# A change to a kernel

A Trainium2 kernel in raw Bass. Each change is traced through the code before it is run; then its result is given, and at the end why.

## The inputs

From the reference program:

~~~python
kernel_name = 'mk_lm_tower_d1_tok_ids512_r4_56e98f'
~~~

The reference program's inputs, by name, type and shape:

~~~text
x: int32 [128, 128]
L0_tok_conv_w: float32 [128, 8000, 3]
L0_attn_ln_g: float32 [128]
L0_attn_ln_b: float32 [128]
L0_attn_Wh: float32 [128, 512]
L0_attn_bh: float32 [512]
L0_attn_Wqk: float32 [128, 128]
L0_attn_bqk: float32 [128]
L0_attn_gamma: float32 [2, 128]
L0_attn_beta: float32 [2, 128]
L0_attn_Wo: float32 [256, 128]
L0_attn_bo: float32 [128]
L0_ffn_ln1_g: float32 [128]
L0_ffn_ln1_b: float32 [128]
L0_ffn_wq: float32 [128, 128]
L0_ffn_wk: float32 [128, 128]
L0_ffn_wv: float32 [128, 128]
L0_ffn_wo: float32 [128, 128]
L0_ffn_ln2_g: float32 [128]
L0_ffn_ln2_b: float32 [128]
L0_ffn_wr: float32 [128, 64]
L0_ffn_w1: float32 [64, 128, 512]
L0_ffn_b1: float32 [64, 512]
L0_ffn_w2: float32 [64, 512, 128]
L0_ffn_b2: float32 [64, 128]
~~~

## The kernel

This version passes the check below. Parts that the changes do not touch are left out, as marked.

~~~python
from contextlib import ExitStack
import numpy as np
import concourse.bass as bass
from concourse import mybir
F32 = mybir.dt.float32
BF16 = mybir.dt.bfloat16
I32 = mybir.dt.int32
U32 = mybir.dt.uint32
ALU = mybir.AluOpType
ACT = mybir.ActivationFunctionType
AX = mybir.AxisListType.X
P = 128
VOCAB = 8000
TAPS = 3
SEQS = 128
G = 4
GROUPS = SEQS // G
N = G * P
HEADS = 8
DH = P // HEADS
E = 64
FF = 512
FC = FF // P
TOKENS = SEQS * P
CAP = 2 * (TOKENS * 2 // E)
SLOTS = E * CAP
ROW = 132
EPS = 1e-5
BACK_PART = 2048
BACK_PARTS = TOKENS * 2 // BACK_PART
NOWHERE = 1 << 24
(C_LNG, C_LNB, C_BQK, C_GA0, C_GA1, C_BE0, C_BE1, C_BG0, C_BG1,
 C_L1G, C_L1B, C_L2G, C_L2B) = range(13)
NVEC = 13
def after(eng, sem, value):
    if not isinstance(value, int) or value > 0:
        eng.wait_ge(sem, value)
def pipelined(eng, body, lag, pairs_from=2):
    for i in range(2 * pairs_from):
        body(i, i // 2, i % 2, lambda l, i=i: 0 <= i - l)
    with eng.Fori(pairs_from, GROUPS // 2) as pair:
        for parity in range(2):
            body(pair * 2 + parity, pair, parity, lambda l: True)
    for i in range(GROUPS, GROUPS + lag):
        body(i, i // 2, i % 2, lambda l, i=i: i - l < GROUPS)
def settle(eng, s):
    eng.sem_inc(s.settled, 1)
class Shared:
    pass
def constants(nc, ctx, s, ins):
    def sb(name, shape, dt=F32):
        return ctx.enter_context(nc.sbuf_tensor(name, shape, dt))
# ... lines 53 to 56 left out
    s.counts = sb("counts", [1, E], I32)
    s.expo = sb("expo", [P, 2 * G])
    const_ready = s.const_ready = ctx.enter_context(nc.semaphore("const_ready"))
    s.settled = ctx.enter_context(nc.semaphore("settled"))
    vec_loaded = ctx.enter_context(nc.semaphore("vec_loaded"))
    with nc.Block() as block:
        @block.sync
        def _(sp):
            sp.dma_start(s.vec[:], ins["vecs"]).then_inc(vec_loaded, 16)
            sp.wait_ge(vec_loaded, 16)
        @block.gpsimd
        def _(pool):
            nc.gpsimd.memset(s.ident[:], 1.0).then_inc(const_ready, 1)
            nc.gpsimd.memset(s.expo[:], -0.5).then_inc(const_ready, 1)
            pool.wait_ge(const_ready, 2)
            nc.gpsimd.affine_select(out=s.ident[:], in_=s.ident[:], compare_op=ALU.is_equal, fill=0.0,
                                    base=0, pattern=[[-1, P]], channel_multiplier=1).then_inc(const_ready, 1)
            pool.wait_ge(const_ready, 3)
def phase1(nc, s, ins):
    with ExitStack() as ctx:
        def sb(name, shape, dt=F32):
            return ctx.enter_context(nc.sbuf_tensor("a_" + name, shape, dt))
        def sem(name):
            return ctx.enter_context(nc.semaphore("a_" + name))
# ... lines 81 to 109 left out
        bank = [ctx.enter_context(nc.psum_tensor(f"a_bank{i}", [P, 512], F32)) for i in range(8)]
# ... lines 111 to 121 left out
        LOADS = 6
        PAIR0 = 3
        with nc.Block() as block:
# ... lines 125 to 139 left out
            def _(pool):
# ... lines 141 to 147 left out
                def body(i, pair, par, on):
                    if on(0):
# ... lines 150 to 155 left out
                        for t in range(G):
                            nc.gpsimd.indirect_dma_start(
                                emb[par][:, t, :], None, ins["table"],
                                bass.IndirectOffsetOnAxis(ap=idx[par][:, t:t + 1], axis=0),
                                bounds_check=VOCAB - 1, oob_is_err=False).then_inc(emb_in[par], 16)
                    if on(1):
                        g, b = i - 1, 1 - par
                        pool.wait_ge(mv_done, G * g + G)
                        after(pool, n_done, g - 1)
                        settle(pool, s)
                        nc.gpsimd.tensor_scalar(ve[:, 0, :], mv[b][:, :, 1], EPS, None, ALU.add).then_inc(ve_done, 1)
                        nc.gpsimd.tensor_scalar(ve[:, 1, :], mv[b][:, :, 1], 1.0 + EPS, EPS * EPS,
                                                ALU.mult, ALU.add).then_inc(ve_done, 1)
                        pool.wait_ge(ve_done, 2 * g + 2)
                        settle(pool, s)
# ... lines 171 to 177 left out
                        nc.gpsimd.tensor_tensor(s.h[:, bass.ds(g * G, G), :], u[:], hb[:],
                                                ALU.add).then_inc(hu_done, 1)
                pipelined(pool, body, 1)
            @block.tensor
            def _(pe):
                pe.wait_ge(loaded, 16 * LOADS)
                pe.wait_ge(shift_made, 4)
                def body(i, pair, par, on):
# ... lines 186 to 204 left out
                    if on(2):
                        pe.wait_ge(nt_done, g + 1)
                        after(pe, vb_done, 2 * g)
                        nc.tensor.matmul(b_x[:], wqk[:], nt[b][:], start=True, stop=True).then_inc(z_ps, 1)
                        nc.tensor.matmul(b_y[:], wh[:, 2 * P:3 * P], nt[b][:], start=True, stop=True).then_inc(g_ps, 1)
                    if on(3):
                        pe.wait_ge(qk_done, 2 * w + 2)
# ... lines 212 to 216 left out
                    if on(2):
                        pe.wait_ge(z_done, g + 1)
                        nc.tensor.matmul(b_x[:], wh[:, 3 * P:4 * P], nt[b][:], start=True, stop=True).then_inc(g_ps, 1)
                    if on(4):
                        pe.wait_ge(vg_done, 2 * x + 2)
# ... lines 222 to 235 left out
                    if on(0):
# ... lines 237 to 239 left out
                        nc.tensor.matmul(b_conv[:], up[:], emb[par][:, :, 2 * P:3 * P], start=False,
                                         stop=True).then_inc(conv_done, 1)
                pipelined(pe, body, 4, PAIR0)
            @block.scalar
# ... lines 244 to 268 left out
            def _(dve):
# ... lines 270 to 273 left out
                def body(i, pair, par, on):
# ... lines 275 to 277 left out
                    if on(2):
                        dve.wait_ge(nt_ps, g + 1)
                        after(dve, v_ps, 2 * (g - 1))
                        nc.vector.tensor_scalar(nt[b][:], b_n[:], s.vec[:, C_LNG:C_LNG + 1], s.vec[:, C_LNB:C_LNB + 1],
                                                ALU.mult, ALU.add).then_inc(nt_done, 1)
                    if on(4):
                        after(dve, o_ps, x)
# ... lines 285 to 287 left out
                    if on(2):
                        dve.wait_ge(z_done, g + 1)
                        after(dve, sim_ps, g - 1)
                        for dst, ga, be in ((q, C_GA0, C_BE0), (k, C_GA1, C_BE1)):
                            nc.vector.tensor_scalar(dst[b][:], z[b][:], s.vec[:, ga:ga + 1], s.vec[:, be:be + 1],
                                                    ALU.mult, ALU.add).then_inc(qk_done, 1)
                    if on(3):
                        dve.wait_ge(sim_ps, w + 1)
                        after(dve, at_done, w)
                        nc.vector.tensor_scalar(r[:], b_s[:], 0.0, 1.0 / P, ALU.max, ALU.mult).then_inc(r_done, 1)
                    if on(1):
# ... lines 299 to 310 left out
                        nc.vector.tensor_tensor(hb[:], h0[d][:], bo[:].rearrange("p (t n) -> p t n", t=1).to_broadcast([P, G, P]),
                                                ALU.add).then_inc(hb_done, 1)
                    if on(4):
                        dve.wait_ge(o_ps, x + 1)
                        dve.wait_ge(hu_done, x + 1)
                        hs = s.h[:, bass.ds(x * G, G), :]
                        nc.vector.tensor_tensor(hs, b_o[:].rearrange("p (t n) -> p t n", t=G), hs,
                                                ALU.add).then_inc(h1_done, 1)
                    if on(2):
                        for half, bk in enumerate((b_y, b_x)):
                            dve.wait_ge(v_ps, 2 * g + 1 + half)
                            after(dve, v_done, 2 * (g - 1) + 1 + half)
                            nc.vector.tensor_tensor(
                                vpre[:, 2 * half:2 * half + 2, :], bk[:].rearrange("p (j n) -> p j n", j=2),
                                bv[:].rearrange("p (j n) -> p j n", j=1).to_broadcast([P, 2, 2 * P]),
                                ALU.add).then_inc(vb_done, 1)
                    if on(0):
                        dve.wait_ge(conv_done, i + 1)
                        after(dve, n_done, i - 1)
                        after(dve, hb_done, i - 1)
                        nc.vector.tensor_tensor(h0[par][:], b_conv[:].rearrange("p (t n) -> p t n", t=G),
                                                emb[par][:, :, P:2 * P], ALU.add).then_inc(h0_done, 1)
                        dve.wait_ge(h0_done, i + 1)
                        after(dve, mv_done, G * i)
# ... lines 335 to 342 left out
def quads(eng, body, lag, first=3):
    for i in range(4 * first):
        body(i, i // 4, i % 4, lambda l, i=i: 0 <= i - l)
    with eng.Fori(first, GROUPS // 4) as quad:
        for ph in range(4):
            body(quad * 4 + ph, quad, ph, lambda l: True)
    for i in range(GROUPS, GROUPS + lag):
        body(i, i // 4, i % 4, lambda l, i=i: i - l < GROUPS)
def phase2(nc, s, ins):
    with ExitStack() as ctx:
        def sb(name, shape, dt=F32):
            return ctx.enter_context(nc.sbuf_tensor("b_" + name, shape, dt))
        def several(name, shape, dt=F32, count=2):
            return [sb(f"{name}{i}", shape, dt) for i in range(count)]
        def sem(name):
            return ctx.enter_context(nc.semaphore("b_" + name))
        def bank(name, cols=512):
            return ctx.enter_context(nc.psum_tensor("b_" + name, [P, cols], F32))
# ... lines 361 to 364 left out
        lane32 = sb("lane32", [P, 1], I32)
        lane_f = sb("lane_f", [P, 1])
        side = sb("side", [P, 4])
        iota_e = sb("iota_e", [P, E], I32)
        iota_f = sb("iota_f", [P, E])
        payload = sb("payload", [P, SEQS, 2], I32)
        before_f = sb("before_f", [P, P])
        before = sb("before", [P, P], BF16)
        ones = sb("ones", [P, P], BF16)
        one_row = sb("one_row", [1, P])
        bn = sb("bn", [P, G, 6])
        mv = several("mv", [P, G, 2])
        ve = sb("ve", [P, 2, G])
        nm = sb("nm", [P, G])
        rs = several("rs", [P, 4, G])
        n = several("n", [P, G, P])
        nn = several("nn", [P, G, P], count=4)
        xt = sb("xt", [P, N])
        q = several("q", [P, N])
# ... lines 384 to 396 left out
        nm2 = sb("nm2", [P, G])
        rs2 = several("rs2", [P, 2, G])
        rows = several("rows", [P, G, 2, ROW], count=4)
        x2t = sb("x2t", [P, N])
        lg = sb("lg", [P, G, E])
        top = sb("top", [P, G, 8])
        topi = sb("topi", [P, G, 8], U32)
        ixf = sb("ixf", [P, G, 2])
        oh = sb("oh", [P, G * 2, E], BF16)
        base = sb("base", [1, E])
        pm = sb("pm", [P, G * 2, E])
        pos = sb("pos", [P, G * 2])
        slot = sb("slot", [P, G * 2])
        sidx = several("sidx", [P, G * 2], I32)
        gap = sb("gap", [P, SEQS])
        far = sb("far", [P, SEQS * 2])
        egap = sb("egap", [P, SEQS])
        kept = sb("kept", [P, SEQS, 2])
        gsum = sb("gsum", [P, SEQS])
        p_s = bank("s", 2048)
        p_v, p_m, b_x, b_y = bank("v"), bank("m"), bank("x"), bank("y")
        loaded, made, sided, filled = sem("loaded"), sem("made"), sem("sided"), sem("filled")
        bn_done, mv_done, ve_done, pow_done, rs_done = sem("bn"), sem("mv"), sem("ve"), sem("pow"), sem("rs")
        n_done, nn_done, nt_ps, xt_done = sem("n"), sem("nn"), sem("nt_ps"), sem("xt")
        q_ps, q_done, k_ps, k_done, v_ps, v_done = (sem(x) for x in ("q_ps", "q", "k_ps", "k", "v_ps", "v"))
        s_ps, mx_done, mt_ps, qa_done, st_ps, ex_done = (sem(x) for x in ("s_ps", "mx", "mt_ps", "qa", "st_ps", "ex"))
        pv_ps, u_done, ta_ps, rd_done, att_done = (sem(x) for x in ("pv_ps", "u", "ta_ps", "rd", "att"))
        at_ps, at_done, wo_ps, xa_done, sum_done = (sem(x) for x in ("at_ps", "at", "wo_ps", "xa", "sum"))
        bn2_done, mv2_done, ve2_done, pow2_done, rs2_done = (sem(x) for x in ("bn2", "mv2", "ve2", "pow2", "rs2"))
        n2_done, rows_done, x2_ps, x2_done, lg_ps, lg_done = (
            sem(x) for x in ("n2", "rows", "x2_ps", "x2", "lg_ps", "lg"))
        top_done, topi_done, ixf_done, gap_done, oh_done = (sem(x) for x in ("top", "topi", "ixf", "gap", "oh"))
        cum_ps, pm_done, pos_done, spot_done, slot_done = (sem(x) for x in ("cum_ps", "pm", "pos", "spot", "slot"))
        egap_done, gate_done, counted, zeros_made, zeroed = (
            sem(x) for x in ("egap", "gate", "counted", "zeros_made", "zeroed"))
        scattered = [sem(f"scattered{i}") for i in range(4)]
        LOADS = 5
        LAG = 8
        SCATTERS = 2 * G
        M_EVEN, M_ODD, ONE_EVEN, ONE_ODD = range(4)
        def pair_cols(r, half):
            return slice(r * 512 + half * 256, r * 512 + half * 256 + 256)
        with nc.Block() as block:
            @block.sync
            def _(sp):
                for dst, src in ((wq, "wq"), (wk, "wk"), (wv, "wv"), (wo, "wo"), (wr, "wr")):
                    sp.dma_start(dst[:], ins[src]).then_inc(loaded, 16)
                sp.wait_ge(loaded, 16 * LOADS)
                sp.wait_ge(zeros_made, 1)
                with sp.Fori(0, BACK_PARTS) as part:
                    sp.wait_ge(wo_ps, (part + 1) * (GROUPS // BACK_PARTS))
                    sp.dma_start(ins["back_parts"][bass.ds(part * P, P)], zeros[:]).then_inc(zeroed, 16)
                sp.wait_ge(zeroed, 16 * BACK_PARTS)
            @block.gpsimd
            def _(pool):
                made_n = [0]
                def make(ins_):
                    ins_.then_inc(made, 1)
                    made_n[0] += 1
                nc_g = nc.gpsimd
                make(nc_g.iota(lane[:], pattern=[[1, 1]], base=0, channel_multiplier=1))
                make(nc_g.memset(before_f[:], 1.0))
                make(nc_g.memset(ones[:], 1.0))
                make(nc_g.memset(one_row[:], 1.0))
                make(nc_g.iota(iota_e[:], pattern=[[1, E]], base=0, channel_multiplier=0))
                make(nc_g.iota(payload[:].rearrange("p s k -> p (s k)"), pattern=[[2 * P, SEQS], [1, 2]], base=0,
                               channel_multiplier=2))
                for b in range(4):
                    make(nc_g.memset(rows[b][:], 0.0))
                for b in range(2):
                    make(nc_g.memset(vone[b][:], 1.0))
                make(nc_g.memset(mxp[:], 0.0))
                make(nc_g.memset(base[:], 0.0))
# ... lines 470 to 477 left out
                def body(i, quad, ph, on):
# ... lines 479 to 481 left out
                    if on(8):
                        pool.wait_ge(slot_done, z + 1)
                        pool.wait_ge(rows_done, 2 * z + 2)
                        settle(pool, s)
                        for t in range(G):
                            for kk in range(2):
                                nc_g.indirect_dma_start(
                                    ins["slots"],
                                    bass.IndirectOffsetOnAxis(ap=sidx[d8 % 2][:, 2 * t + kk:2 * t + kk + 1], axis=0),
                                    rows[d8][:, t, kk, :], None, bounds_check=SLOTS - 1,
                                    oob_is_err=False).then_inc(scattered[d8], 16)
                    if on(6):
                        pool.wait_ge(n2_done, r + 1)
                        settle(pool, s)
                        nc_g.tensor_copy(rows[d6][:, :, 1, 0:P], rows[d6][:, :, 0, 0:P]).then_inc(rows_done, 1)
                        nc_g.tensor_copy(rows[d6][:, :, :, P:P + 1].bitcast(I32).rearrange("p t k a -> p t (k a)"),
                                         payload[:, bass.ds(r * G, G), :]).then_inc(rows_done, 1)
                    if on(0):
# ... lines 500 to 504 left out
                        settle(pool, s)
                        nc_g.tensor_scalar(ve[:, 0, :], mv[b][:, :, 1], EPS, None, ALU.add).then_inc(ve_done, 1)
                        nc_g.tensor_scalar(ve[:, 1, :], mv[b][:, :, 1], 1.0 + EPS, EPS * EPS,
                                           ALU.mult, ALU.add).then_inc(ve_done, 1)
                        nc_g.tensor_scalar(nm[:], mv[b][:, :, 0], -1.0, None, ALU.mult).then_inc(ve_done, 1)
                        pool.wait_ge(ve_done, 3 * i + 3)
                        settle(pool, s)
# ... lines 512 to 518 left out
                    if on(5):
                        pool.wait_ge(xa_done, f + 1)
                        settle(pool, s)
                        hs = s.h[:, bass.ds(f * G, G), :]
                        nc_g.tensor_tensor(hs, xa[c5][:], hs, ALU.add).then_inc(sum_done, 1)
                        pool.wait_ge(mv2_done, G * f + G)
                        after(pool, rs2_done, f)
                        after(pool, n2_done, f - 1)
                        settle(pool, s)
                        nc_g.tensor_scalar(ve2[:], mv2[c5][:, :, 1], EPS, None, ALU.add).then_inc(ve2_done, 1)
                        nc_g.tensor_scalar(nm2[:], mv2[c5][:, :, 0], -1.0, None, ALU.mult).then_inc(ve2_done, 1)
                        pool.wait_ge(ve2_done, 2 * f + 2)
                        settle(pool, s)
                        nc_g.tensor_tensor(rs2[c5][:, 0, :], ve2[:], s.expo[:, 0:G], ALU.pow).then_inc(pow2_done, 1)
                        pool.wait_ge(pow2_done, f + 1)
                        settle(pool, s)
                        nc_g.tensor_tensor(rs2[c5][:, 1, :], rs2[c5][:, 0, :], nm2[:], ALU.mult).then_inc(rs2_done, 1)
                quads(pool, body, LAG)
                for b in range(4):
                    pool.wait_ge(scattered[b], 16 * SCATTERS * (GROUPS // 4))
            @block.tensor
            def _(pe):
                pe.wait_ge(loaded, 16 * LOADS)
                pe.wait_ge(made, s.made2)
                def body(i, quad, ph, on):
# ... lines 544 to 549 left out
                    def scores(h):
                        pair = 2 * w + h
                        pe.wait_ge(q_done, w + 1)
                        pe.wait_ge(k_done, 2 * w + 2)
                        after(pe, ex_done, pair - 1)
                        for half in range(2):
                            t = 2 * h + half
                            for r4 in range(4):
                                lane4 = slice(32 * r4, 32 * r4 + 32)
                                last = nc.tensor.matmul(p_s[:, pair_cols(r4, half)], q[c][lane4, t * P:(t + 1) * P],
                                                        kp[c][lane4, :, t * P:(t + 1) * P], start=True, stop=True)
                        last.then_inc(s_ps, 1)
                    def turned_scores(grp, buf, h, newest):
                        pair = 2 * grp + h
                        pe.wait_ge(mx_done, newest)
                        pe.wait_ge(qa_done, pair + 1)
                        for half in range(2):
                            t = 2 * h + half
                            for eo in range(2):
                                for r4 in range(4):
                                    lane4 = slice(32 * r4, 32 * r4 + 32)
                                    at = r4 * 512 + (2 * half + eo) * P
                                    last = nc.tensor.matmul(p_s[:, at:at + P], kp[buf][lane4, eo, t * P:(t + 1) * P],
                                                            qa[h][lane4, 2 * half + eo, :], start=True, stop=True)
                        last.then_inc(st_ps, 1)
                    def turn_max(h):
                        pair = 2 * w + h
                        pe.wait_ge(mx_done, pair + 1)
                        after(pe, att_done, pair - 2)
                        for k4 in range(4):
                            at = k4 * P + 16 * (k4 % 2)
                            last = nc.tensor.transpose(p_m[:, k4 * P:(k4 + 1) * P], mxp[:, at:at + P], s.ident[:])
                        last.then_inc(mt_ps, 1)
                    def weigh(h):
                        pair = 2 * x + h
                        pe.wait_ge(ex_done, pair + 1)
                        pe.wait_ge(v_done, x + 1)
                        after(pe, u_done, pair)
                        for half in range(2):
                            for eo in range(2):
                                k4 = 2 * half + eo
                                for r4 in range(4):
                                    last = nc.tensor.matmul(p_v[32 * r4:32 * r4 + 32, k4 * P:(k4 + 1) * P],
                                                            vone[d][:, 2 * h + half, 2 * r4 + eo, :], et[h][:, r4, k4, :],
                                                            start=True, stop=True)
                        last.then_inc(pv_ps, 1)
                    def turn_out(h):
                        pair = 2 * x + h
                        pe.wait_ge(u_done, pair + 1)
                        if on(3):
                            pe.wait_ge(qa_done, pair + 3)
                        else:
                            after(pe, att_done, pair)
                        for k4 in range(4):
                            last = nc.tensor.transpose(p_m[:, k4 * P:(k4 + 1) * P], uu[h][:, k4 * P:(k4 + 1) * P], s.ident[:])
                        last.then_inc(ta_ps, 1)
# ... lines 606 to 612 left out
                        last.then_inc(nt_ps, 1)
                    if on(5):
                        pe.wait_ge(att_done, 2 * f + 2)
                        after(pe, lg_done, r)
                        for t in range(G):
                            last = nc.tensor.transpose(b_y[:, t * P:(t + 1) * P], att[e][:, t, :], s.ident[:])
                        last.then_inc(at_ps, 1)
                    if on(4):
                        if on(7):
                            pe.wait_ge(pm_done, 2 * o)
                        weigh(0)
                        turned_scores(x, d, 1, 2 * x + 3 if on(3) else 2 * x + 2)
                    if on(3):
                        turn_max(0)
                    if on(5):
                        pe.wait_ge(at_done, f + 1)
                        for t in range(G):
                            last = nc.tensor.matmul(b_y[:, t * P:(t + 1) * P], att_t[:, t * P:(t + 1) * P], wo[:],
                                                    start=True, stop=True)
                        last.then_inc(wo_ps, 1)
                    if on(2):
                        pe.wait_ge(xt_done, g + 1)
                        nc.tensor.matmul(b_x[:], wq[:], xt[:], start=True, stop=True).then_inc(q_ps, 1)
                    if on(4):
                        turn_out(0)
                    if on(3):
                        scores(1)
                    if on(7):
                        pe.wait_ge(oh_done, o + 1)
                        after(pe, pm_done, 2 * o)
                        if on(4):
                            pe.wait_ge(u_done, 2 * x + 1)
                        by_rank = oh[:].rearrange("p (t k) e -> p k t e", k=2)
                        for kk in range(2):
                            nc.tensor.matmul(p_v[:, 0:G * E], before[:], by_rank[:, kk], start=(kk == 0), stop=False,
                                             skip_group_check=True)
                        for t in range(G):
                            for kk in range(2):
                                nc.tensor.matmul(
                                    p_v[:, (t + 1) * E:(G + 1) * E].rearrange("p (t e) -> p t e", e=E), ones[:],
                                    by_rank[:, kk, t:t + 1, :].to_broadcast([P, G - t, E]), start=False, stop=False,
                                    skip_group_check=True)
                        nc.tensor.matmul(p_v[:, 0:(G + 1) * E].rearrange("p (t e) -> p t e", e=E), one_row[:],
                                         base[:].rearrange("p (a e) -> p a e", a=1).to_broadcast([1, G + 1, E]),
                                         start=False, stop=True, skip_group_check=True).then_inc(cum_ps, 1)
                    if on(2):
                        pe.wait_ge(q_done, g + 1)
                        nc.tensor.matmul(b_x[:], wk[:], xt[:], start=True, stop=True).then_inc(k_ps, 1)
                    if on(6):
                        pe.wait_ge(n2_done, r + 1)
                        if on(5):
                            pe.wait_ge(xa_done, f + 1)
                        after(pe, lg_done, r)
                        for t in range(G):
                            last = nc.tensor.transpose(b_y[:, t * P:(t + 1) * P], rows[d6][:, t, 0, 0:P], s.ident[:])
                        last.then_inc(x2_ps, 1)
                    if on(3):
                        turned_scores(w, c, 0, 2 * w + 2)
                    if on(4):
                        if on(7):
                            pe.wait_ge(pm_done, 2 * o + 2)
                        weigh(1)
                    if on(3):
                        turn_max(1)
                    if on(2):
                        pe.wait_ge(k_done, 2 * g + 2)
                        for t in range(G):
                            last = nc.tensor.matmul(b_x[:, t * P:(t + 1) * P], xt[:, t * P:(t + 1) * P], wv[:],
                                                    start=True, stop=True)
                        last.then_inc(v_ps, 1)
# ... lines 683 to 692 left out
            def _(act):
                act.wait_ge(made, s.made2)
                act.wait_ge(sided, 6)
                def body(i, quad, ph, on):
# ... lines 697 to 702 left out
                    def exps(grp, h):
                        pair = 2 * grp + h
                        act.wait_ge(st_ps, pair + 1)
                        after(act, pv_ps, pair - 1)
                        nc.scalar.activation(et[h][:].rearrange("p a k n -> p (a k n)"), p_s[:], ACT.Exp).then_inc(ex_done, 1)
                    def unload(h):
                        pair = 2 * x + h
                        act.wait_ge(pv_ps, pair + 1)
                        after(act, ta_ps, pair - 1)
                        nc.scalar.copy(uu[h][:], p_v[:]).then_inc(u_done, 1)
                    if on(2):
                        act.wait_ge(nt_ps, g + 1)
# ... lines 715 to 779 left out
                quads(act, body, LAG - 1)
                act.wait_ge(gap_done, GROUPS)
                nc.scalar.activation(egap[:], gap[:], ACT.Exp).then_inc(egap_done, 1)
            @block.vector
            def _(dve):
                V = nc.vector
# ... lines 786 to 795 left out
                def stats(src, bnb, mvb, bn_sem, mv_sem, k0):
                    after(dve, mv_sem, G * k0)
                    settle(dve, s)
                    for t in range(G):
                        V.bn_stats(bnb[:, t, :], src(t)).then_inc(bn_sem, 1)
                    for t in range(G):
                        dve.wait_ge(bn_sem, G * k0 + t + 1)
                        settle(dve, s)
                        V.bn_aggr(mvb[:, t, :], bnb[:, t, :]).then_inc(mv_sem, 1)
                def body(i, quad, ph, on):
# ... lines 806 to 809 left out
                    def maxes(h):
                        pair = 2 * w + h
                        dve.wait_ge(s_ps, pair + 1)
                        after(dve, mt_ps, pair)
                        V.tensor_reduce(mxp[:, 16:16 + 4 * P].rearrange("p (k r z) -> p r k z", k=4, z=32)[:, :, :, 0],
                                        p_s[:].rearrange("p (r k j) -> p r k j", r=4, k=4), AX, ALU.max,
                                        negate=True).then_inc(mx_done, 1)
                    def lower(h):
                        pair = 2 * w + h
                        dve.wait_ge(mt_ps, pair + 1)
                        after(dve, st_ps, pair - 1)
                        V.tensor_tensor(qa[h][:].rearrange("p (s e) n -> p s e n", e=2),
                                        p_m[:].rearrange("p (s e n) -> p s e n", s=2, e=2),
                                        q[c][:, 2 * h * P:2 * h * P + 2 * P].rearrange("p (s e n) -> p s e n", s=2, e=1)
                                        .to_broadcast([P, 2, 2, P]), ALU.add).then_inc(qa_done, 1)
                    def normalise(h):
                        pair = 2 * x + h
                        dve.wait_ge(ta_ps, pair + 1)
                        after(dve, at_ps, x - 1)
                        out4 = p_m[:].rearrange("p (k r z) -> p k r z", k=4, z=32)
                        V.reciprocal(rd[:], out4[:, :, :, DH]).then_inc(rd_done, 1)
                        dve.wait_ge(rd_done, pair + 1)
                        V.tensor_tensor(att[d][:, 2 * h:2 * h + 2, :].rearrange("p t (e r z) -> p (t e) r z", e=2, z=DH),
                                        out4[:, :, :, 0:DH],
                                        rd[:].rearrange("p k (r z) -> p k r z", z=1).to_broadcast([P, 4, 4, DH]),
                                        ALU.mult).then_inc(att_done, 1)
# ... lines 836 to 859 left out
                    if on(5):
# ... lines 861 to 864 left out
                        V.tensor_tensor(xa[e][:], b_y[:].rearrange("p (t n) -> p t n", t=G), nn[(ph - 5) % 4][:],
                                        ALU.add).then_inc(xa_done, 1)
                    if on(4):
                        normalise(0)
                    if on(0):
                        after(dve, rs_done, i - 1)
                        settle(dve, s)
                        stats(lambda t: s.h[:, bass.ds(i * G + t, 1), :].rearrange("p a n -> p (a n)"), bn, mv[ph % 2],
                              bn_done, mv_done, i)
                    if on(3):
                        maxes(1)
                    if on(7):
                        dve.wait_ge(cum_ps, o + 1)
                        V.tensor_tensor(
                            pm[:].rearrange("p (t k) e -> p t k e", k=2),
                            p_v[:, 0:G * E].rearrange("p (t a e) -> p t a e", a=1, e=E).to_broadcast([P, G, 2, E]),
                            oh[:].rearrange("p (t k) e -> p t k e", k=2), ALU.mult).then_inc(pm_done, 1)
                        V.tensor_copy(base[:], p_v[0:1, G * E:(G + 1) * E]).then_inc(pm_done, 1)
                        dve.wait_ge(pm_done, 2 * o + 1)
                        V.tensor_reduce(pos[:], pm[:], AX, ALU.add).then_inc(pos_done, 1)
                        dve.wait_ge(pos_done, o + 1)
                        V.scalar_tensor_tensor(slot[:], ixf[:].rearrange("p t k -> p (t k)"), float(CAP), pos[:],
                                               ALU.mult, ALU.add).then_inc(spot_done, 1)
                        V.tensor_scalar(far[:, bass.ds(o * 2 * G, 2 * G)], pos[:], float(CAP), float(NOWHERE),
                                        ALU.is_ge, ALU.mult).then_inc(spot_done, 1)
                        dve.wait_ge(spot_done, 2 * o + 2)
                        if on(9):
                            dve.wait_ge(scattered[(ph - 9) % 4], (quad + (ph - 9) // 4 + 1) * (16 * SCATTERS))
                        V.tensor_tensor(sidx[(ph - 7) % 2][:], slot[:], far[:, bass.ds(o * 2 * G, 2 * G)],
                                        ALU.add).then_inc(slot_done, 1)
                    if on(5):
                        dve.wait_ge(xa_done, f + 1)
                        after(dve, rs2_done, f - 1)
                        settle(dve, s)
                        stats(lambda t: xa[e][:, t, :], bn2, mv2[e], bn2_done, mv2_done, f)
                    if on(3):
                        lower(1)
                    if on(4):
                        normalise(1)
                quads(dve, body, LAG - 1)
                dve.wait_ge(pm_done, 2 * GROUPS)
                V.tensor_copy(s.counts[:], base[:]).then_inc(counted, 1)
                dve.wait_ge(slot_done, GROUPS)
                V.tensor_scalar(kept[:].rearrange("p s k -> p (s k)"), far[:], 0.0, None, ALU.is_equal).then_inc(gate_done, 1)
                dve.wait_ge(egap_done, 1)
                V.tensor_scalar(gsum[:], egap[:], 1.0, None, ALU.add).then_inc(gate_done, 1)
                dve.wait_ge(gate_done, 2)
                V.reciprocal(gsum[:], gsum[:]).then_inc(gate_done, 1)
                dve.wait_ge(gate_done, 3)
                V.tensor_tensor(s.gates[:, :, 0], gsum[:], kept[:, :, 0], ALU.mult).then_inc(gate_done, 1)
                V.tensor_tensor(egap[:], gsum[:], egap[:], ALU.mult).then_inc(gate_done, 1)
                dve.wait_ge(gate_done, 5)
                V.tensor_tensor(s.gates[:, :, 1], egap[:], kept[:, :, 1], ALU.mult).then_inc(gate_done, 1)
                dve.wait_ge(gate_done, 6)
                dve.wait_ge(counted, 1)
def phase3(nc, s, ins):
    UNIT = ((0, 1), (1, 1), (2, 2), (4, 4))
    NU = len(UNIT)
    BUFS = 4
    assert sum(n for _, n in UNIT) * P == CAP
    with ExitStack() as ctx:
        def sb(name, shape, dt=F32):
            return ctx.enter_context(nc.sbuf_tensor("c_" + name, shape, dt))
        def sem(name):
            return ctx.enter_context(nc.semaphore("c_" + name))
# ... lines 930 to 936 left out
        p_x, p_y = ([ctx.enter_context(nc.psum_tensor(f"c_{x}{i}", [P, 512], F32)) for i in range(2)] for x in ("px", "py"))
        p_h = [ctx.enter_context(nc.psum_tensor(f"c_ph{i}", [P, 512], F32)) for i in range(FC)]
# ... lines 939 to 947 left out
            def step(i, quad, ph, on):
                if on(0):
                    eng.load(regs[ph], s.counts[0:1, bass.ds(i, 1)])
                body(i, quad, ph, on, lambda l: regs[(ph - l) % 4])
# ... lines 952 to 971 left out
        def counting(eng, done, e, steps=1):
            def skipped(u):
                eng.wait_ge(done, (e * NU + u) * steps)
                eng.sem_inc(done, (NU - u) * steps)
            return skipped
        with nc.Block() as block:
# ... lines 978 to 983 left out
                    def load(u):
                        first, n = UNIT[u]
                        sp.dma_start(xin[ph][:, first:first + n, :],
                                     ins["slots"][bass.ds(e * CAP + first * P, n * P)].rearrange("(p t) n -> p t n", t=n)
                                     ).then_inc(x_loaded[ph][u], 16)
                    def skipped(u):
                        for v in range(u, NU):
                            sp.sem_inc(x_loaded[ph][v], 16)
# ... lines 992 to 998 left out
            def _(pe):
                def body(i, quad, ph, on, count):
                    def turn(u):
                        e, b = i, ph
                        first, n = UNIT[u]
                        pe.wait_ge(x_loaded[b][u], 16 * quad + 16)
                        after(pe, xt_done, NU * e + u - 1)
                        for t in range(n):
                            last = nc.tensor.transpose(p_x[u % 2][:, t * P:(t + 1) * P], xin[b][:, first + t, 0:P], s.ident[:])
                        last.then_inc(x_ps, 1)
                    def layer1(u):
# ... lines 1010 to 1016 left out
                        for ch in range(FC):
                            if u > 0:
                                pe.wait_ge(ht_done, FC * (NU * e + u - 1) + ch + 1)
                            nc.tensor.matmul(p_h[ch][:, 0:n * P], w12[b][:, 0:FF].rearrange("p (f c) -> p c f", c=FC)[:, ch, :],
                                             xt[b % 2][:, cols], start=True, stop=True).then_inc(h_ps, 1)
                    def layer2(u):
                        e, b = i - 2, (ph - 2) % 4
                        first, n = UNIT[u]
                        pe.wait_ge(ht_done, FC * (NU * e + u) + FC)
                        after(pe, y_done, NU * e + u - 1)
                        for t in range(n):
                            for ch in range(FC):
                                last = nc.tensor.matmul(p_y[u % 2][:, t * P:(t + 1) * P],
                                                        ht[b % 2][:, ch, (first + t) * P:(first + t + 1) * P],
                                                        w12[b][:, FF + ch * P:FF + (ch + 1) * P], start=(ch == 0), stop=(ch == FC - 1))
                        last.then_inc(y_ps, 1)
# ... lines 1033 to 1049 left out
                    def gelu(u):
                        e, b = i - 1, (ph - 1) % 2
                        first, n = UNIT[u]
                        if u == 0:
                            after(act, y_ps, NU * (e - 2) + NU)
                        for ch in range(FC):
                            act.wait_ge(h_ps, FC * (NU * e + u) + ch + 1)
                            settle(act, s)
                            nc.scalar.activation(ht[b][:, ch, first * P:(first + n) * P], p_h[ch][:, 0:n * P],
                                                 ACT.Gelu_apprx_tanh, bias=b1[:, bass.ds(e * FC + ch, 1)]).then_inc(ht_done, 1)
# ... lines 1060 to 1064 left out
            def _(dve):
                def body(i, quad, ph, on, count):
                    def affine(u):
                        e, b = i, ph % 2
                        first, n = UNIT[u]
                        if u == 0:
                            after(dve, h_ps, FC * (NU * (e - 2) + NU))
                        dve.wait_ge(x_ps, NU * e + u + 1)
                        nc.vector.tensor_scalar(xt[b][:, first * P:(first + n) * P], p_x[u % 2][:, 0:n * P],
                                                s.vec[:, C_L2G:C_L2G + 1], s.vec[:, C_L2B:C_L2B + 1],
                                                ALU.mult, ALU.add).then_inc(xt_done, 1)
                    def result(u):
                        e, b = i - 2, (ph - 2) % 4
                        first, n = UNIT[u]
                        dve.wait_ge(y_ps, NU * e + u + 1)
                        if u == 0:
                            after(dve, buffers_sent, e - 1)
                        nc.vector.tensor_tensor(y[b % 2][:, first:first + n, :],
                                                p_y[u % 2][:, 0:n * P].rearrange("p (t n) -> p t n", t=n),
                                                w12[b][:, 2 * FF:].rearrange("p (t n) -> p t n", t=1).to_broadcast([P, n, P]),
                                                ALU.add).then_inc(y_done, 1)
                    if on(0):
                        affine(0)
# ... lines 1088 to 1095 left out
            def _(pool):
# ... lines 1097 to 1099 left out
                def body(i, quad, ph, on, count):
                    def keep_dest(u):
                        e, b = i, ph
                        first, n = UNIT[u]
                        pool.wait_ge(x_loaded[b][u], 16 * quad + 16)
                        settle(pool, s)
                        nc.gpsimd.tensor_copy(dest[b][:, first:first + n],
                                              xin[b][:, first:first + n, P:P + 1].bitcast(I32).rearrange("p t a -> p (t a)")
                                              ).then_inc(dest_done, 1)
                    def send(u):
                        e, b = i - 2, (ph - 2) % 4
                        first, n = UNIT[u]
                        pool.wait_ge(y_done, NU * e + u + 1)
                        pool.wait_ge(dest_done, NU * e + u + 1)
                        settle(pool, s)
                        for t in range(first, first + n):
                            nc.gpsimd.indirect_dma_start(
                                ins["back"], bass.IndirectOffsetOnAxis(ap=dest[b][:, t:t + 1], axis=0),
                                y[b % 2][:, t, :], None, bounds_check=2 * TOKENS - 1, oob_is_err=False).then_inc(sent[u], 16)
                        pool.reg_add(issued[u], issued[u], 16 * n)
                    def landed(u):
                        pool.wait_ge(sent[u], issued[u])
                        settle(pool, s)
# ... lines 1123 to 1133 left out
def phase4(nc, s, ins, out):
    BUFS = 4
    with ExitStack() as ctx:
        def sb(name, shape, dt=F32):
            return ctx.enter_context(nc.sbuf_tensor("d_" + name, shape, dt))
        def sem(name):
            return ctx.enter_context(nc.semaphore("d_" + name))
# ... lines 1141 to 1147 left out
        def groups(eng, body):
            for i in range(BUFS):
                body(i, 0, i)
            with eng.Fori(1, GROUPS // BUFS) as quad:
                for ph in range(BUFS):
                    body(quad * BUFS + ph, quad, ph)
        with nc.Block() as block:
            @block.sync
            def _(sp):
                def body(i, quad, ph):
                    after(sp, res_done, i - BUFS + 1)
                    sp.dma_start(got[ph][:], ins["back_tokens"][:, bass.ds(i * G, G)]).then_inc(got_in[ph], 16)
                groups(sp, body)
            @block.scalar
            def _(act):
                def body(i, quad, ph):
                    act.wait_ge(got_in[ph], 16 * quad + 16)
                    after(act, res_done, i - 1)
                    for t in range(G):
                        last = nc.scalar.activation(second[ph % 2][:, t, :], got[ph][:, t, 1, :], ACT.Copy,
                                                    scale=s.gates[:, bass.ds(i * G + t, 1), 1])
                    last.then_inc(second_done, 1)
                groups(act, body)
            @block.vector
            def _(dve):
                def body(i, quad, ph):
                    dve.wait_ge(got_in[ph], 16 * quad + 16)
                    for t in range(G):
                        last = nc.vector.scalar_tensor_tensor(
                            part[ph % 2][:, t, :], got[ph][:, t, 0, :], s.gates[:, bass.ds(i * G + t, 1), 0],
                            s.h[:, bass.ds(i * G + t, 1), :].rearrange("p a n -> p (a n)"), ALU.mult, ALU.add)
                    last.then_inc(part_done, 1)
                    dve.wait_ge(part_done, i + 1)
                    dve.wait_ge(second_done, i + 1)
                    after(dve, stored[ph], 16 * quad)
                    nc.vector.tensor_tensor(res[ph][:], part[ph % 2][:], second[ph % 2][:], ALU.add).then_inc(res_done, 1)
                groups(dve, body)
            @block.gpsimd
            def _(pool):
                def body(i, quad, ph):
                    pool.wait_ge(res_done, i + 1)
                    settle(pool, s)
                    pool.dma_start(out[:, bass.ds(i * G, G)], res[ph][:]).then_inc(stored[ph], 16)
                groups(pool, body)
                for b in range(BUFS):
                    pool.wait_ge(stored[b], 16 * (GROUPS // BUFS))
_DRAM = ["table", "ids", "vecs", "Wh", "bh", "bo", "Wqk", "Wo", "wq", "wk", "wv", "wo", "wr", "w12", "b1"]
def build(nc, ins, out):
    slots = nc.dram_tensor("slots", [SLOTS, ROW], F32).ap()
    back = nc.dram_tensor("back", [2 * TOKENS, P], F32).ap()
# ... lines 1198 to 1209 left out
def kernel(**inputs):
# ... lines 1211 to 1230 left out
    ins = {k: nc.dram_tensor("in_" + k, arrays[k].shape, mybir.dt.from_np(arrays[k].dtype), kind="ExternalInput").ap()
           for k in _DRAM}
    out = nc.dram_tensor("out", [SEQS, P, P], F32, kind="ExternalOutput").ap()
# ... lines 1234 to 1237 left out
~~~

## The check

Each version is built for the chip and then run in the instruction-level simulator with its race detector on. The run must end, and the outputs must be finite and agree with the reference within bounds. A version can fail by a data race, a semaphore race, a deadlock, NaN or inf, wrong values, a read of memory that it has not written, or a refusal by the build. The simulator fills memory that was never written with NaN and refuses most reads of bytes that still belong to an earlier tile.

## Change 1, to the kernel above

~~~diff
--- before.py
+++ after.py
@@ -371,7 +371,6 @@
         before_f = sb("before_f", [P, P])
         before = sb("before", [P, P], BF16)
         ones = sb("ones", [P, P], BF16)
-        one_row = sb("one_row", [1, P])
         bn = sb("bn", [P, G, 6])
         mv = several("mv", [P, G, 2])
         ve = sb("ve", [P, 2, G])
@@ -403,7 +402,8 @@
         topi = sb("topi", [P, G, 8], U32)
         ixf = sb("ixf", [P, G, 2])
         oh = sb("oh", [P, G * 2, E], BF16)
-        base = sb("base", [1, E])
+        base = sb("base", [P, E])
+        cb = sb("cb", [P, G, E])
         pm = sb("pm", [P, G * 2, E])
         pos = sb("pos", [P, G * 2])
         slot = sb("slot", [P, G * 2])
@@ -426,7 +426,8 @@
         n2_done, rows_done, x2_ps, x2_done, lg_ps, lg_done = (
             sem(x) for x in ("n2", "rows", "x2_ps", "x2", "lg_ps", "lg"))
         top_done, topi_done, ixf_done, gap_done, oh_done = (sem(x) for x in ("top", "topi", "ixf", "gap", "oh"))
-        cum_ps, pm_done, pos_done, spot_done, slot_done = (sem(x) for x in ("cum_ps", "pm", "pos", "spot", "slot"))
+        cum_ps, cb_done, pm_done, pos_done, spot_done, slot_done = (
+            sem(x) for x in ("cum_ps", "cb", "pm", "pos", "spot", "slot"))
         egap_done, gate_done, counted, zeros_made, zeroed = (
             sem(x) for x in ("egap", "gate", "counted", "zeros_made", "zeroed"))
         scattered = [sem(f"scattered{i}") for i in range(4)]
@@ -457,7 +458,6 @@
                 make(nc_g.iota(lane[:], pattern=[[1, 1]], base=0, channel_multiplier=1))
                 make(nc_g.memset(before_f[:], 1.0))
                 make(nc_g.memset(ones[:], 1.0))
-                make(nc_g.memset(one_row[:], 1.0))
                 make(nc_g.iota(iota_e[:], pattern=[[1, E]], base=0, channel_multiplier=0))
                 make(nc_g.iota(payload[:].rearrange("p s k -> p (s k)"), pattern=[[2 * P, SEQS], [1, 2]], base=0,
                                channel_multiplier=2))
@@ -619,7 +619,7 @@
                         last.then_inc(at_ps, 1)
                     if on(4):
                         if on(7):
-                            pe.wait_ge(pm_done, 2 * o)
+                            pe.wait_ge(cb_done, 2 * o)
                         weigh(0)
                         turned_scores(x, d, 1, 2 * x + 3 if on(3) else 2 * x + 2)
                     if on(3):
@@ -639,7 +639,7 @@
                         scores(1)
                     if on(7):
                         pe.wait_ge(oh_done, o + 1)
-                        after(pe, pm_done, 2 * o)
+                        after(pe, cb_done, 2 * o)
                         if on(4):
                             pe.wait_ge(u_done, 2 * x + 1)
                         by_rank = oh[:].rearrange("p (t k) e -> p k t e", k=2)
@@ -648,13 +648,11 @@
                                              skip_group_check=True)
                         for t in range(G):
                             for kk in range(2):
-                                nc.tensor.matmul(
+                                last = nc.tensor.matmul(
                                     p_v[:, (t + 1) * E:(G + 1) * E].rearrange("p (t e) -> p t e", e=E), ones[:],
-                                    by_rank[:, kk, t:t + 1, :].to_broadcast([P, G - t, E]), start=False, stop=False,
-                                    skip_group_check=True)
-                        nc.tensor.matmul(p_v[:, 0:(G + 1) * E].rearrange("p (t e) -> p t e", e=E), one_row[:],
-                                         base[:].rearrange("p (a e) -> p a e", a=1).to_broadcast([1, G + 1, E]),
-                                         start=False, stop=True, skip_group_check=True).then_inc(cum_ps, 1)
+                                    by_rank[:, kk, t:t + 1, :].to_broadcast([P, G - t, E]), start=False,
+                                    stop=(t == G - 1 and kk == 1), skip_group_check=True)
+                        last.then_inc(cum_ps, 1)
                     if on(2):
                         pe.wait_ge(q_done, g + 1)
                         nc.tensor.matmul(b_x[:], wk[:], xt[:], start=True, stop=True).then_inc(k_ps, 1)
@@ -670,7 +668,7 @@
                         turned_scores(w, c, 0, 2 * w + 2)
                     if on(4):
                         if on(7):
-                            pe.wait_ge(pm_done, 2 * o + 2)
+                            pe.wait_ge(cb_done, 2 * o + 2)
                         weigh(1)
                     if on(3):
                         turn_max(1)
@@ -875,12 +873,16 @@
                         maxes(1)
                     if on(7):
                         dve.wait_ge(cum_ps, o + 1)
+                        V.tensor_tensor(cb[:], p_v[:, 0:G * E].rearrange("p (t e) -> p t e", e=E),
+                                        base[:].rearrange("p (a e) -> p a e", a=1).to_broadcast([P, G, E]),
+                                        ALU.add).then_inc(cb_done, 1)
+                        dve.wait_ge(cb_done, 2 * o + 1)
+                        V.tensor_tensor(base[:], p_v[:, G * E:(G + 1) * E], base[:], ALU.add).then_inc(cb_done, 1)
                         V.tensor_tensor(
                             pm[:].rearrange("p (t k) e -> p t k e", k=2),
-                            p_v[:, 0:G * E].rearrange("p (t a e) -> p t a e", a=1, e=E).to_broadcast([P, G, 2, E]),
+                            cb[:].rearrange("p t (a e) -> p t a e", a=1).to_broadcast([P, G, 2, E]),
                             oh[:].rearrange("p (t k) e -> p t k e", k=2), ALU.mult).then_inc(pm_done, 1)
-                        V.tensor_copy(base[:], p_v[0:1, G * E:(G + 1) * E]).then_inc(pm_done, 1)
-                        dve.wait_ge(pm_done, 2 * o + 1)
+                        dve.wait_ge(pm_done, o + 1)
                         V.tensor_reduce(pos[:], pm[:], AX, ALU.add).then_inc(pos_done, 1)
                         dve.wait_ge(pos_done, o + 1)
                         V.scalar_tensor_tensor(slot[:], ixf[:].rearrange("p t k -> p (t k)"), float(CAP), pos[:],
@@ -902,8 +904,8 @@
                     if on(4):
                         normalise(1)
                 quads(dve, body, LAG - 1)
-                dve.wait_ge(pm_done, 2 * GROUPS)
-                V.tensor_copy(s.counts[:], base[:]).then_inc(counted, 1)
+                dve.wait_ge(cb_done, 2 * GROUPS)
+                V.tensor_copy(s.counts[:], base[0:1, :]).then_inc(counted, 1)
                 dve.wait_ge(slot_done, GROUPS)
                 V.tensor_scalar(kept[:].rearrange("p s k -> p (s k)"), far[:], 0.0, None, ALU.is_equal).then_inc(gate_done, 1)
                 dve.wait_ge(egap_done, 1)
~~~

### Trace

1. The hunks, in order.
 - `one_row` ([1, P] in SBUF) is removed.
 - `base` grows from [1, E] to [P, E], and `cb` [P, G, E] F32 is new.
 - Semaphore `cb_done` is new; `pm_done` stays.
 - The Pool memset of `one_row` goes, so there is one `make` fewer.
 - PE, before `weigh(0)`: the wait moves from `pm_done` 2*o to `cb_done` 2*o.
 - PE, counting block: `after` moves to `cb_done` 2*o. The `one_row` x `base` matmul goes, and `cum_ps` now rides on the last `ones` matmul with `stop` there.
 - PE, before `weigh(1)`: the wait becomes `cb_done` 2*o+2.
 - DVE on(7): `cb` = `p_v` + `base`, then `base` += `p_v[:, G*E:(G+1)*E]`, then `pm` from `cb`. The `pm_done` wait becomes o+1.
 - DVE tail: wait `cb_done` 2*GROUPS, then copy `base[0:1, :]` to `s.counts`.

2. Space and semaphores. `base` goes from 256 B on one partition to 256 B on all, but a one-partition tensor already reserves its bytes on every partition. `one_row` frees 512 B and `cb` takes 4*64*4 = 1024 B, so the net growth is 512 B per partition. The total cannot be formed from the printed lines, and the growth is small. One semaphore is added to roughly 64 in this phase.

3. Does losing one `make` strand a wait on `made`? `make` counts in `made_n[0]` beside each increment. PE and ACT wait for `s.made2`, which is assigned in a left-out line. The Python counter falls together with the increments, and no printed line holds a literal count. The printed lines show no stranded wait.

4. Who writes `base` before its first read? `make(nc_g.memset(base[:], 0.0))` is a full slice, so it now covers all 128 partitions. The old reader was PE, behind `pe.wait_ge(made, s.made2)`. The new first reader is DVE at o=0, after `dve.wait_ge(cum_ps, 1)`. `cum_ps` reaches 1 only through PE, which waited for `s.made2` first. The memset is therefore ordered before the DVE read, even with DVE's own opening lines left out.

5. PSUM values of the counting group, G=4, E=64. The `before` matmul with kk=0 has `start=True` and writes columns 0..255. By the Trainium skill's PSUM page this clears the written bits of the whole 2 KiB bank in the quadrants written, here all four. kk=1 adds.
 The `ones` matmul at t=0, kk=0 writes columns 64..319 with broadcast [P, 4, E]. It adds on 64..255 and overwrites on 256..319, whose bits are clear. t=0, kk=1 adds there. At t=3 the columns are 256..319 with [P, 1, E].
 So none of columns 0..319 carries the previous `weigh` data. Block t holds the within-tile count before the row plus the totals of earlier tiles. Block 4 holds the group's total, the same on every partition because `ones` is [P, P].

6. Does moving `stop` to a matmul that covers only columns 256..319 matter? The old stopping matmul covered 0..319. On the chip, the skill's PSUM page says `last_mm` has no observable effect. Every matmul here keeps `skip_group_check=True`. The last one issued is t=3, kk=1, and `last.then_inc(cum_ps, 1)` attaches to it. The TensorE page says matmuls start and complete in program order, so `cum_ps` covers the whole group.

7. Arithmetic over trips. At o=0 `base` is 0, so `cb` = `p_v` block and `base` becomes total 0 on each partition. At o=1 `cb` = local count + total 0, what the removed rank-one matmul used to add. At o=31 `base` ends as the total over 32 groups. All counts are integers of at most 32768, exact in fp32. `pm` = `cb` broadcast over k times `oh`, the same product as before. The final `s.counts` takes row 0, shape [1, E], equal to every other row.

8. Operand legality. `cb` add: one PSUM input, one SBUF input, SBUF output, all [P, 4, 64]. `base` add: one PSUM input, and `base` both read and written at identical addresses. `pm` product: two SBUF inputs starting at partition 0, with `cb` as "p t (a e) -> p t a e", a=1, broadcast to [P, 4, 2, 64]. Only one PSUM tensor input appears in each instruction, as the PSUM page requires.

9. Same-engine hazards on DVE. Could `base +=` overwrite `base` while `cb`'s add reads it? `dve.wait_ge(cb_done, 2 * o + 1)` stands between them. Does `pm` read a finished `cb`? The same wait precedes it. Does `pos` read a finished `pm`? With one increment per trip, `pm_done` >= o+1 names exactly this product.
 Next trip, `cb` is overwritten only after that `pm_done` wait, and `pm` only after `pos_done` o+1.

10. The `base` update at trip o has no DVE wait on its own increment before trip o+1 reads `base`. Is that an unordered read-after-write? At trip 1 DVE waits `cum_ps` >= 2. PE gives that second increment only after `after(pe, cb_done, 2)`, which needs both increments of trip 0. At o=16 PE's value is 32, at o=31 it is 62. The chain passes through PE each trip and closes the hazard.

11. Bank `p_v` between PE and DVE. The two DVE reads of `p_v` are now exactly the two `cb_done` increments; `pm` no longer touches PSUM. `weigh(1)` waits for 2*o+2, so it cannot write during them. `weigh(0)` of the next trip waits 2*(o+1) minus nothing, which is again both reads of the previous trip. In the tail, without on(4), the counting block still has `after(pe, cb_done, 2 * o)`. ACT reads `p_v` in `unload`, and the counting block keeps `u_done` 2*x+1.

12. Deadlock? In one body PE issues the counting group, then `weigh(1)` waits `cb_done` 2*o+2. DVE reaches both adds from `cum_ps` and its own first add, so nothing waits on the later `weigh(1)`. `cb_done` can rise to 2*o+2 only after `cum_ps` o+1. The tail wait of 64 equals 2*32 increments.

13. Remaining users of `pm_done`. Every printed wait with the doubled count has moved: PE's three, DVE's in-body one, and the tail. The lines that write `oh` are left out. The `pm` read of `oh` is finished by `dve.wait_ge(pm_done, o + 1)` on DVE's own queue, and PE's reads by `cum_ps`. No printed waiter still expects two increments a trip.

14. Weighing. The riskiest new access is the read of `base` across trips, closed by `after(pe, cb_done, 2 * o)` before `cum_ps`. The remaining doubt is a left-out wait on `pm_done` or `made`; the printed lines give no fault. The forecast is a pass.

Verdict before the run: it passes the check (chance of passing: 86 in 100).

### Result

The version passed the check. It also gave the right result on a Trainium2 chip.

## Why change 1 passed

A near version deadlocked:

~~~text
DeadlockException: Deadlock detected!
simulate(): machine quiescent with 5 timeline(s) still parked — deadlock:
  Core 0: PE waits for DVE, DVE waits for PE.
  The program has branches, so an instruction said to be still to come may never run.
  Core 0: PE is stuck at I-3380 (EventSemaphore, just before kernel.py:592): b_pm (Sem190) is 1 and must be >= 2. DVE I-7013 (TensorTensor, kernel.py:881) would add 1, but comes 30 instructions after I-6968, where DVE is stuck; 14 more instructions would add to it.
[cut]
~~~

From that version to this one:

~~~diff
--- before.py
+++ after.py
@@ -620,5 +620,5 @@
                     if on(4):
                         if on(7):
-                            pe.wait_ge(pm_done, 2 * o)
+                            pe.wait_ge(cb_done, 2 * o)
                         weigh(0)
                         turned_scores(x, d, 1, 2 * x + 3 if on(3) else 2 * x + 2)
~~~

The change removes one of the two increments per trip on `pm_done`: the `V.tensor_copy(base[:], ...)` that carried the second is gone, so `pm_done` now ends trip o at o+1. Every wait that counted two per trip had to be recounted, as DVE's `dve.wait_ge(pm_done, o + 1)` is, or moved to `cb_done`, whose two increments sit on the two DVE adds that read `p_v`. One of them is the wait before `weigh(0)`; `pe.wait_ge(cb_done, 2 * o)` keeps it right, and it also means both reads of the previous trip's counts in `p_v` are done before `weigh(0)` overwrites that bank.

The near version differs in that line alone and keeps `pe.wait_ge(pm_done, 2 * o)`. Its message has PE stuck with `b_pm` at 1, needing 2. That fits o=1: trip 0 gave one increment, and the wait asks for 2*1. The increment to 2 is on a DVE TensorTensor still to come, by its semaphore the `pm` product, which waits for `cum_ps` 2. PE gives that only after this wait, so the cycle closes. DVE itself is parked 30 instructions earlier, at a wait that the cut message does not show.

The rule comes from the code and the message: a wait's target must match the increments its semaphore still receives.

The trace in hindsight. The forecast was right. Steps 11 to 13 decided it: the two `p_v` reads are the two `cb_done` increments, the cycle of waits is open, and every printed doubled wait was moved or recounted. Step 13's "PE's three, DVE's in-body one, and the tail" recounts correctly against the diff.

Step 11's "In the tail, without on(4)" is true of only part of the tail. The tail condition is `i - l < GROUPS`, so with on(7) at i=32 to 35 on(4) still holds; it drops from i=36. The `after` does stand there.

Steps 3, 13 and 14 left doubts about unprinted waits on `made` and `pm_done`; the pass, in the simulator and on the chip, shows none that blocked the run.

To carry over. When a change alters how many times per trip a semaphore is incremented, find every wait on it across all engines and recompute its target for trips 0 and 1, since one stale target can close a cycle.
